# A change to a kernel

A Trainium2 kernel in Tile. Each change is traced through the code before it is run; then its result is given, and at the end why.

## The reference

~~~python
import numpy as np
import jax
import jax.numpy as jnp
def _softmax(x, axis=-1):
    return jax.nn.softmax(x, axis=axis)
def _gelu(x):
    return jax.nn.gelu(x, approximate=True)
def _silu(x):
    return jax.nn.silu(x)
def _sigmoid(x):
    return jax.nn.sigmoid(x)
def _layernorm(x, axis=-1, eps=1e-05):
    m = jnp.mean(x, axis=axis, keepdims=True)
    v = jnp.var(x, axis=axis, keepdims=True)
    return (x - m) / jnp.sqrt(v + eps)
def _scatter_add(tgt, idx, src, axis=0):
    return tgt.at[idx].add(src)
def _segment_sum(src, seg, n):
    return jax.ops.segment_sum(src, seg, n)
kernel_name = 'mk_macaron_d1_jaxref_r4_5a853a'
def setup_inputs(seed: int=0):
    np.random.seed(seed)
    _w = jnp.asarray
    def _L0_attn_setup():
        import jax, jax.numpy as jnp
        import numpy as np
        B, S, D, H = (2, 512, 256, 16)
        HD = D // H
        key = jax.random.key(seed)
        ks = jax.random.split(key, 5)
        return {'x': jax.random.normal(ks[0], (B, S, D), dtype=jnp.float32), 'qkv_w': jax.random.normal(ks[1], (3 * D, D), dtype=jnp.float32) * (1.0 / np.sqrt(D)), 'qkv_b': jax.random.normal(ks[2], (3 * D,), dtype=jnp.float32) * 0.02, 'proj_w': jax.random.normal(ks[3], (D, D), dtype=jnp.float32) * (1.0 / np.sqrt(D)), 'proj_b': jax.random.normal(ks[4], (D,), dtype=jnp.float32) * 0.02}
    _L0_attn_in = _L0_attn_setup()
    def _L0_ffn_setup():
        import jax, jax.numpy as jnp
        import numpy as np
        TOP_K = 4
        CAP_FACTOR = 4
        def swiglu(x, w1, w2, w3):
            return jax.nn.silu(x @ w1) * (x @ w3) @ w2
        key = jax.random.key(seed)
        ks = jax.random.split(key, 8)
        B, S, D, H, E = (2, 512, 256, 128, 32)
        Hs = 2 * H
        sd = lambda *sh: 1.0 / np.sqrt(sh[-2])
        x = jax.random.normal(ks[0], (B, S, D), dtype=jnp.float32)
        Wg = jax.random.normal(ks[1], (D, E), dtype=jnp.float32) * (1.0 / np.sqrt(D))
        W1 = jax.random.normal(ks[2], (E, D, H), dtype=jnp.float32) * (1.0 / np.sqrt(D))
        W3 = jax.random.normal(ks[3], (E, D, H), dtype=jnp.float32) * (1.0 / np.sqrt(D))
        W2 = jax.random.normal(ks[4], (E, H, D), dtype=jnp.float32) * (1.0 / np.sqrt(H))
        Ws1 = jax.random.normal(ks[5], (D, Hs), dtype=jnp.float32) * (1.0 / np.sqrt(D))
        Ws3 = jax.random.normal(ks[6], (D, Hs), dtype=jnp.float32) * (1.0 / np.sqrt(D))
        Ws2 = jax.random.normal(ks[7], (Hs, D), dtype=jnp.float32) * (1.0 / np.sqrt(Hs))
        return {'x': x, 'Wg': Wg, 'W1': W1, 'W2': W2, 'W3': W3, 'Ws1': Ws1, 'Ws2': Ws2, 'Ws3': Ws3}
    _L0_ffn_in = _L0_ffn_setup()
    _d = {'L0_attn_x': _L0_attn_in['x'], 'L0_attn_qkv_w': _L0_attn_in['qkv_w'], 'L0_attn_qkv_b': _L0_attn_in['qkv_b'], 'L0_attn_proj_w': _L0_attn_in['proj_w'], 'L0_attn_proj_b': _L0_attn_in['proj_b'], 'L0_ffn_Wg': _L0_ffn_in['Wg'], 'L0_ffn_W1': _L0_ffn_in['W1'], 'L0_ffn_W2': _L0_ffn_in['W2'], 'L0_ffn_W3': _L0_ffn_in['W3'], 'L0_ffn_Ws1': _L0_ffn_in['Ws1'], 'L0_ffn_Ws2': _L0_ffn_in['Ws2'], 'L0_ffn_Ws3': _L0_ffn_in['Ws3']}
    _x0 = _d['L0_attn_x']
    _d['L0_attn_x'] = jax.random.normal(jax.random.fold_in(jax.random.key(seed), 1), (1, 4096, 256), dtype=_x0.dtype)
    del _x0
    return _d
def reference(L0_attn_x, L0_attn_qkv_w, L0_attn_qkv_b, L0_attn_proj_w, L0_attn_proj_b, L0_ffn_Wg, L0_ffn_W1, L0_ffn_W2, L0_ffn_W3, L0_ffn_Ws1, L0_ffn_Ws2, L0_ffn_Ws3):
    def _L0_attn_ref(x, qkv_w, qkv_b, proj_w, proj_b):
        import jax, jax.numpy as jnp
        import numpy as np
        B, S, D, H = (2, 512, 256, 16)
        HD = D // H
        b, s, d = x.shape
        qkv = jnp.einsum('bsd,ed->bse', x, qkv_w) + qkv_b
        qkv = qkv.reshape(b, s, 3, H, HD)
        q = jnp.transpose(qkv[:, :, 0], (0, 2, 1, 3))
        k = jnp.transpose(qkv[:, :, 1], (0, 2, 1, 3))
        v = jnp.transpose(qkv[:, :, 2], (0, 2, 1, 3))
        scale = 1.0 / jnp.sqrt(jnp.asarray(HD, dtype=x.dtype))
        scores = jnp.einsum('bhqe,bhke->bhqk', q, k) * scale
        attn = jax.nn.softmax(scores, axis=-1)
        out = jnp.einsum('bhqk,bhke->bhqe', attn, v)
        out = jnp.transpose(out, (0, 2, 1, 3)).reshape(b, s, d)
        out = jnp.einsum('bsd,ed->bse', out, proj_w) + proj_b
        return out
    def _L0_ffn_ref(x, Wg, W1, W2, W3, Ws1, Ws2, Ws3):
        import jax, jax.numpy as jnp
        import numpy as np
        TOP_K = 4
        CAP_FACTOR = 4
        def swiglu(x, w1, w2, w3):
            return jax.nn.silu(x @ w1) * (x @ w3) @ w2
        B, S, D = x.shape
        E = Wg.shape[1]
        T = B * S
        xf = x.reshape(T, D)
        scores = jax.nn.softmax(xf @ Wg, axis=-1)
        weights, indices = jax.lax.top_k(scores, TOP_K)
        P = T * TOP_K
        pair_expert = indices.reshape(-1)
        pair_token = jnp.repeat(jnp.arange(T), TOP_K)
        pair_weight = weights.reshape(-1).astype(xf.dtype)
        C = CAP_FACTOR * P // E
        y = jnp.zeros_like(xf)
        for e in range(E):
            pos = jnp.nonzero(pair_expert == e, size=C, fill_value=P)[0]
            valid = pos < P
            safe = jnp.minimum(pos, P - 1)
            tok = jnp.where(valid, pair_token[safe], 0)
            w = jnp.where(valid, pair_weight[safe], 0.0)
            xg = xf[tok]
            out = swiglu(xg, W1[e], W2[e], W3[e]) * w[:, None]
            y = y.at[tok].add(out)
        z = swiglu(xf, Ws1, Ws2, Ws3)
        return (y + z).reshape(B, S, D)
    x = L0_attn_x
    x = x + 0.5 * _L0_ffn_ref(_layernorm(x, axis=-1), L0_ffn_Wg, L0_ffn_W1, L0_ffn_W2, L0_ffn_W3, L0_ffn_Ws1, L0_ffn_Ws2, L0_ffn_Ws3)
    x = x + _L0_attn_ref(_layernorm(x, axis=-1), L0_attn_qkv_w, L0_attn_qkv_b, L0_attn_proj_w, L0_attn_proj_b)
    x = x + 0.5 * _L0_ffn_ref(_layernorm(x, axis=-1), L0_ffn_Wg, L0_ffn_W1, L0_ffn_W2, L0_ffn_W3, L0_ffn_Ws1, L0_ffn_Ws2, L0_ffn_Ws3)
    return x
_drawn_inputs = setup_inputs
def setup_inputs(seed=0):
    import zlib
    import numpy as np
    out = dict(_drawn_inputs(seed))
    spreads = {}
    factors = {'L0_attn_proj_b': 3.162}
    for name, (base, spread) in spreads.items():
        noise = np.random.default_rng([zlib.crc32(name.encode()), seed]).standard_normal(out[name].shape)
        drawn = base * np.exp(spread * noise) if base else spread * noise
        out[name] = jnp.asarray(drawn.astype(out[name].dtype))
    for name, factor in factors.items():
        out[name] = (out[name] * factor).astype(out[name].dtype)
    return out
~~~

## The kernel

This version passes the check below. Parts that the changes do not touch are left out, as marked.

~~~python
from contextlib import ExitStack
import concourse.bass as bass
import concourse.tile as tile
from concourse import mybir
from concourse._compat import with_exitstack
from concourse.bass_isa import ReduceOp
from concourse.masks import make_identity, make_upper_triangular
F32 = mybir.dt.float32
I32 = mybir.dt.int32
U32 = mybir.dt.uint32
AF = mybir.ActivationFunctionType
ALU = mybir.AluOpType
AX = mybir.AxisListType
PSUM = bass.MemoryType.PSUM
DRAM = bass.MemoryType.DRAM
P = 128
T = 4096
D = 256
NT = T // P
NC = D // P
EPS = 1e-5
NH = 16
HD = 16
HP = 32
NG = NH * HP // P
HG = NH // NG
HV = HD + 1
QB = 512
QT = QB // P
NQB = T // QB
SCALE = 0.25
SAFE = 60.0
E = 32
K = 4
H = 128
# ... lines 36 to 42 stand in the diff
NSLOT = E * S0 + NOVMAX * BO
CLEARED = E * S0 + NOV * BO
LATER = (3, 4, 5, 6)
PIECES = 24
RW = D + 2 * K
KR = K + 1
BIG = float(1 << 20)
ORDERED = {getattr(mybir.EngineType, n) for n in ("PE", "Activation", "DVE", "SP")}
@with_exitstack
def kernel_body(
    ctx: ExitStack,
# ... lines 54 to 56 left out
    bqk: bass.AP,
    bv: bass.AP,
    wproj: bass.AP,
# ... lines 60 to 62 left out
    ws13: bass.AP,
    ws2: bass.AP,
    out: bass.AP,
):
    nc = tc.nc
    const = ctx.enter_context(tc.tile_pool(name="const", bufs=1))
    dram = ctx.enter_context(tc.tile_pool(name="dram", bufs=1, space=DRAM))
    x_in = x.rearrange("b (t p) d -> p (b t) d", p=P)
    x_out = out.rearrange("b (t p) d -> p (b t) d", p=P)
    xgs = [dram.tile([NSLOT + P, RW], F32, name=f"xg{i}") for i in range(2)]
    ys = dram.tile([NSLOT + T * KR, D], F32, name="ys")
    by_token = ys[NSLOT:, :].rearrange("(t p k) d -> p t k d", p=P, k=KR)
    x1 = dram.tile([T, D], F32, name="x1")
    x1_at = x1[:].rearrange("(t p) d -> p t d", p=P)
    xTd = dram.tile([len(LATER), P, NC * QB], F32, name="xTd")
    qd = dram.tile([NQB, NG // 2, 2 * HG, HV, QB], F32, name="qd")
    ident = const.tile([P, P], F32, name="ident")
    make_identity(nc, ident[:])
    before = const.tile([P, P], F32, name="before")
    make_upper_triangular(nc, before[:], val=1.0, diag=False)
    ones = const.tile([P, P], F32, name="ones")
    nc.gpsimd.memset(ones[:], 1.0)
    def iota(name, shape, pattern, base, step):
        t = const.tile(shape, F32, name=name)
        nc.gpsimd.iota(
            t[:], pattern, base=base, channel_multiplier=step, allow_small_or_imprecise_dtypes=True
        )
        return t
    iota_e = iota("iota_e", [P, E], [[1, E]], 0, 0)
    iota_b = iota("iota_b", [P, NOVMAX], [[1, NOVMAX]], 0, 0)
    iota_p = iota("iota_p", [P, 1], [[0, 1]], 0, 1)
# ... lines 94 to 118 stand in the diff
            st = pool.tile([P, 6], F32, tag="st", name="st")
            nc.vector.bn_stats(st[:], xt[:, i, :])
            nc.vector.bn_aggr(mv[:, i, :], st[:])
        ve = pool.tile([P, n], F32, tag="ve", name="ve")
        nc.vector.tensor_scalar(ve[:], mv[:, :, 1], EPS, None, ALU.add)
        r = pool.tile([P, n], F32, tag="r", name="r")
        r2 = pool.tile([P, n], F32, tag="r2", name="r2")
        nc.vector.tensor_scalar(
            r2[:].bitcast(I32), ve[:].bitcast(I32), 1, None, ALU.arith_shift_right
        )
        nc.vector.tensor_scalar(
            r[:].bitcast(I32), r2[:].bitcast(I32), -1.0, float(0x5F3759DF), ALU.mult, ALU.add
        )
        for _ in range(3):
            nc.vector.scalar_tensor_tensor(r2[:], r[:], -0.5, r[:], ALU.mult, ALU.mult)
            nc.vector.tensor_mul(r2[:], r2[:], ve[:])
            nc.vector.scalar_tensor_tensor(r[:], r2[:], 1.5, r[:], ALU.add, ALU.mult)
        yield
        if on_act:
            nc.vector.scalar_tensor_tensor(r2[:], mv[:, :, 0], -1.0, r[:], ALU.mult, ALU.mult)
        for i in range(n):
            if on_act:
                nc.scalar.activation(
                    xn[i], xt[:, i, :], AF.Identity, bias=r2[:, i : i + 1], scale=r[:, i : i + 1]
                )
            else:
                nc.vector.tensor_scalar(
                    xn[i], xt[:, i, :], mv[:, i, 0:1], r[:, i : i + 1], ALU.subtract, ALU.mult
                )
    def turned(pm, xn, n, xT, copy):
        for c in range(NC):
            for i0 in range(0, n, QT):
                tp = pm.tile([P, QB], F32, tag="m", name="tp")
                for i in range(QT):
                    nc.tensor.transpose(
                        tp[:, i * P : (i + 1) * P], xn[i0 + i][:, c * P : (c + 1) * P], ident[:]
                    )
# ... lines 156 to 165 stand in the diff
                t = keep.tile([P, m], F32, name=f"{name}{index}")
# ... lines 167 to 185 stand in the diff
            yield
            yield from turned(pm, rows, n, xT, self.copy)
            lg = pm.tile([P, n, E], F32, tag="m", name="lg")
            for t in range(n):
                for c in range(NC):
                    nc.tensor.matmul(
                        lg[:, t, :],
                        xT[:, c, t * P : (t + 1) * P],
                        wg_sb[:, c, :],
                        start=(c == 0),
                        stop=(c == NC - 1),
                    )
            red = tile([P, n], "red")
            sc = tile(shape, "sc")
            nc.vector.tensor_reduce(red[:], lg[:], AX.X, ALU.max)
# ... lines 201 to 204 left out
            nc.vector.tensor_reduce(den[:], sc[:], AX.X, ALU.add)
            nc.vector.reciprocal(den[:], den[:])
            nc.vector.tensor_tensor(sc[:], sc[:], over_e(den[:]), ALU.mult)
# ... lines 208 to 212 left out
            nc.vector.tensor_scalar(
                xr[:, :, D + K :], iota_y[:, :n, :], float(t0 * P * KR), None, ALU.add
            )
            idxf = xr[:, :, D : D + K]
            nc.vector.tensor_copy(idxf, idx[:, :, 0:K])
            yield
            hot = [tile(shape, f"hot{k}") for k in range(K)]
            mask = tile(shape, "mask")
            for k in range(K):
                nc.vector.tensor_tensor(
                    hot[k][:], over_t(iota_e[:]), over_e(idxf[:, :, k]), ALU.is_equal
# ... lines 224 to 238 left out
            nc.vector.tensor_copy(cum[:, 0, :], count[:])
# ... lines 240 to 253 left out
            begin, number, had = (self.given[:, i, ch, :] for i in range(3))
# ... lines 255 to 257 left out
            nc.vector.tensor_tensor_scan(end[:], ones[:, 0:E], number, total[:], ALU.mult, ALU.add)
# ... lines 259 to 262 left out
            nc.vector.tensor_scalar(
                anew[:], anew[:], float(BO), float(E * S0 - S0), ALU.mult, ALU.add
            )
            nc.vector.tensor_sub(anew[:], anew[:], shift[:])
            full = tile([P, E], "full")
            nc.vector.tensor_scalar(full[:], held[:], float(BO), float(S0), ALU.mult, ALU.add)
            behind = tile([P, E], "behind")
            nc.vector.tensor_sub(behind[:], shift[:], first[:])
            over = tile(shape, "over")
            nc.vector.tensor_scalar(over[:], pos[:], float(CAP), BIG, ALU.is_ge, ALU.mult)
            nc.vector.tensor_tensor(over[:], over[:], over_t(first[:]), ALU.add)
            step = tile(shape, "step")
            nc.vector.scalar_tensor_tensor(
                step[:], pos[:], float(S0), over_t(behind[:]), ALU.is_ge, ALU.mult
# ... lines 277 to 279 left out
            nc.vector.tensor_tensor(step[:], step[:], over_t(anew[:]), ALU.mult)
# ... lines 281 to 284 left out
            nc.vector.tensor_add(shift[:], shift[:], full[:])
            nc.vector.tensor_copy(held[:], need[:])
            yield
            slot = tile([P, n, K], "slot")
            for k in range(K):
                nc.vector.tensor_mul(hot[k][:], hot[k][:], pos[:])
                nc.vector.tensor_reduce(slot[:, :, k], hot[k][:], AX.X, ALU.add)
            beyond = tile([P, n, K], "beyond")
            nc.vector.tensor_scalar(beyond[:], slot[:], BIG, -BIG, ALU.is_ge, ALU.mult)
            nc.vector.tensor_add(self.sidx[:, chunk, :], slot[:], beyond[:])
            nc.vector.tensor_scalar(beyond[:], slot[:], BIG, 0.5, ALU.is_lt, ALU.mult)
            nc.vector.tensor_mul(self.wk[:, chunk, :], top[:, :, 0:K], beyond[:])
            group = f"scatter{self.index}"
            for t in range(n):
                for k in range(K):
                    ins = nc.gpsimd.indirect_dma_start(
                        out=self.xg[:],
                        out_offset=bass.IndirectOffsetOnAxis(
                            ap=self.sidx[:, t0 + t, k : k + 1], axis=0
                        ),
                        in_=xr[:, t, :],
                        in_offset=None,
                    ).ins
                    tc.declare_no_dep(ins, group=group, reason="rows of their own")
                    tc.add_to_no_dep_group(group, ins)
# ... lines 310 to 316 stand in the diff
                    for j in range(2):
                        ps = pm.tile([P, QB], F32, tag="m", name="sh_ps")
                        h0 = j * HS + hc * P
                        for c in range(NC):
                            nc.tensor.matmul(
                                ps[:],
                                ws13_sb[:, c, h0 : h0 + P],
                                xT[:, c, i0 * P : (i0 + QT) * P],
                                start=(c == 0),
                                stop=(c == NC - 1),
                            )
                        if j == 0:
                            th = pool.tile([P, QB], F32, tag="th", name="th")
                            nc.scalar.activation(th[:], ps[:], AF.Tanh, scale=0.5)
                            nc.vector.scalar_tensor_tensor(
                                u[:], th[:], 1.0, ps[:], ALU.add, ALU.mult
# ... lines 333 to 336 left out
                for i in range(0, QT, 2):
                    o = pm.tile([P, 2, D], F32, tag="m", name="so")
                    for j in range(2):
                        for hc in range(nh):
                            nc.tensor.matmul(
                                o[:, j, :],
                                hT[:, hc, (i + j) * P : (i + j + 1) * P],
                                ws2_sb[:, hc, :],
                                start=(hc == 0),
                                stop=(hc == nh - 1),
                            )
                    t = i0 + i
                    nc.vector.scalar_tensor_tensor(
# ... lines 350 to 357 stand in the diff
            for hc in range(nh):
                pair = []
                for j in range(2):
                    ps = pm.tile([P, QB], F32, tag="m", name="sh_ps")
                    h0 = j * HS + hc * P
                    for c in range(NC):
                        nc.tensor.matmul(
                            ps[:],
                            ws13_sb[:, c, h0 : h0 + P],
                            xT[:, c, :],
                            start=(c == 0),
                            stop=(c == NC - 1),
                        )
                    pair.append(ps)
                th = pool.tile([P, QB], F32, tag="th", name="th", bufs=2 * bufs - 2)
# ... lines 373 to 375 left out
            hT = pool.tile([P, nh, QB], F32, tag="shT", name="shT", bufs=bufs)
            for hc, (th, h1, h3) in enumerate(made):
                u = pool.tile([P, QB], F32, tag="u", name="u")
                nc.vector.scalar_tensor_tensor(u[:], th[:], 1.0, h1[:], ALU.add, ALU.mult)
                nc.vector.tensor_mul(hT[:, hc, :], u[:], h3[:])
            yield
            for i in range(0, QT, 2):
                o = pm.tile([P, 2, D], F32, tag="m", name="so")
                for j in range(2):
                    for hc in range(nh):
                        nc.tensor.matmul(
                            o[:, j, :],
                            hT[:, hc, (i + j) * P : (i + j + 1) * P],
                            ws2_sb[:, hc, :],
                            start=(hc == 0),
                            stop=(hc == nh - 1),
                        )
                part = xt[:, i : i + 2, :]
                nc.vector.scalar_tensor_tensor(part, o[:], 0.25, part, ALU.mult, ALU.add)
            nc.sync.dma_start(by_token[:, t0 : t0 + QT, K, :], xt)
            yield
        def low(self, pool):
            least = pool.tile([P, 1], F32, name="least", bufs=1)
            nc.vector.tensor_reduce(least[:], self.count[:], AX.X, ALU.min)
            flag = pool.tile([P, 1], I32, name="low", bufs=1)
# ... lines 401 to 407 stand in the diff
                at[:],
                [[0, E], [P, n]],
                base=0,
                channel_multiplier=1,
                allow_small_or_imprecise_dtypes=True,
            )
            row = pool.tile(shape, F32, name="low_row", bufs=1)
            nc.gpsimd.iota(
                row[:],
                [[S0, E], [P, n]],
# ... lines 418 to 421 left out
            count = self.count[:].unsqueeze(2).to_broadcast(shape)
            nc.vector.tensor_tensor(at[:], at[:], count, ALU.is_lt)
            nc.vector.tensor_scalar(at[:], at[:], float(NSLOT), None, ALU.mult)
            nc.vector.tensor_add(row[:], row[:], at[:])
            away = pool.tile([P, 1], F32, name="low_away", bufs=1)
            nc.vector.tensor_scalar(away[:], iota_p[:], float(NSLOT), None, ALU.add)
# ... lines 428 to 431 left out
            for i in range(E * n):
                nc.gpsimd.indirect_dma_start(
                    out=self.xg[:],
# ... lines 435 to 438 left out
        def experts(self, low=None):
            if low is not None:
                few = nc.values_load(low[0:1, 0:1], min_val=0, max_val=1)
                with tc.If(few > 0), tc.tile_pool(name="low", bufs=1) as pool:
                    self.clear_low(pool)
            with (
                tc.tile_pool(name=f"expert{self.index}", bufs=3, reuse_waits="tile") as pool,
                tc.tile_pool(name=f"ps_t{self.index}", bufs=2, space=PSUM) as ps_t,
                tc.tile_pool(name=f"ps_h{self.index}", bufs=4, space=PSUM) as ps_h,
                tc.tile_pool(name=f"ps_o{self.index}", bufs=2, space=PSUM) as ps_o,
            ):
                ps = (ps_t, ps_h, ps_o)
                with tc.manual_schedule(engines=ORDERED):
                    blocks = []
                    for e in range(E):
                        blocks.append(("expert", e))
                        blocks += [
                            ("more", b) for b in range(e * NOV // E, (e + 1) * NOV // E)
                        ]
                    self.run_blocks(blocks, pool, ps)
                    large = nc.values_load(self.more[0:1, 0:1], min_val=0, max_val=1)
                    with tc.If(large > 0):
                        self.clear_rest(pool, ps_t, self.halves)
                        self.run_blocks([("more", b) for b in range(NOV, NOVMAX)], pool, ps)
        def share_out(self, pool, pm, scratch):
            def tile(n, name, dtype=F32, pool=pool):
                name = f"{name}_{self.index}"
                return pool.tile([P, n], dtype, tag=name, name=name, bufs=1)
# ... lines 467 to 481 left out
            nch = P // E
# ... lines 483 to 511 left out
        def clear_rest(self, pool, ps_t, halves):
            nch = P // E
# ... lines 514 to 552 left out
        def run_blocks(self, blocks, pool, ps):
# ... lines 554 to 557 left out
            def rows(i):
# ... lines 559 to 587 left out
        def load_rows(self, kind, i, pool):
# ... lines 589 to 595 left out
            rows = self.xg[r : r + n * P, :].rearrange("(p i) d -> p i d", p=P)
# ... lines 597 to 600 left out
        def turn(self, b, pool, ps_t):
            n, xb = b["n"], b["xb"]
            xT = pool.tile([P, NC, S0], F32, tag="xT", name="xT", bufs=2)
# ... lines 604 to 624 left out
            b["xT"], b["toi"] = xT, toi
        def first_half(self, b, pool, ps_h):
            w, xT, n = b["w"], b["xT"], b["n"]
            h = []
            for j in range(2):
                ps = ps_h.tile([P, S0], F32, tag="h", name="h")
                for c in range(NC):
                    nc.tensor.matmul(
                        ps[:, : n * P],
                        w[:, (j * NC + c) * H : (j * NC + c + 1) * H],
                        xT[:, c, : n * P],
                        start=(c == 0),
                        stop=(c == NC - 1),
                    )
                h.append(ps)
            s1 = pool.tile([P, S0], F32, tag="s1", name="s1", bufs=2)
            nc.scalar.activation(s1[:, : n * P], h[0][:, : n * P], AF.Silu)
            hT = pool.tile([P, S0], F32, tag="hT", name="hT", bufs=2)
            nc.vector.tensor_mul(hT[:, : n * P], s1[:, : n * P], h[1][:, : n * P])
            b["hT"] = hT
        def second_half(self, b, pool, ps_o):
            w2, hT, n = b["w"][:, 2 * NC * H :], b["hT"], b["n"]
            yb = pool.tile([P, S0 // P, D], F32, tag="yb", name="yb", bufs=6)
            group = f"send{self.index}"
            for i0 in range(0, n, 2):
                m = min(2, n - i0)
                o = ps_o.tile([P, 2, D], F32, tag="o", name="o")
                for i in range(m):
                    nc.tensor.matmul(
                        o[:, i, :], hT[:, (i0 + i) * P : (i0 + i + 1) * P], w2, start=True, stop=True
                    )
                if i0 % 4:
                    nc.scalar.copy(yb[:, i0 : i0 + m, :], o[:, :m, :])
                else:
                    nc.vector.tensor_copy(yb[:, i0 : i0 + m, :], o[:, :m, :])
            for i in range(n):
# ... lines 661 to 666 left out
                tc.declare_no_dep(ins, group=group, reason="rows of their own")
                tc.add_to_no_dep_group(group, ins)
        def finished(self, pool, t, xt):
            y = pool.tile([P, KR, D], F32, tag="y", name="y")
            nc.sync.dma_start(y[:], by_token[:, t, :, :])
            self.add_up(y, t, xt)
        def add_up(self, y, t, xt):
            for k in range(K):
                nc.vector.scalar_tensor_tensor(
                    xt,
                    y[:, k, :],
                    self.wk[:, t, k : k + 1],
                    y[:, K, :] if k == 0 else xt,
                    ALU.mult,
# ... lines 681 to 687 stand in the diff
            tc.manual_schedule(engines=ORDERED),
        ):
# ... lines 690 to 732 stand in the diff
                        h * QT,
                        pool,
                        pm,
                    )
            half = halves()
            late = []
            def finish():
# ... lines 740 to 754 stand in the diff
                next(two, None)
                if ch + 2 < nch:
# ... lines 757 to 764 stand in the diff
                next(it)
                next(it)
                finish()
                late.append(it)
            finish()
        return flag
    def projections(layer, side):
        keep, kT, v = side
        norm = keep.tile([P, 2, NQB], F32, name="norm")
        sums = keep.tile([P, NC, NQB], F32, name="sums")
        with (
            tc.tile_pool(name="proj", bufs=2, reuse_waits="tile") as pool,
            tc.tile_pool(name="ps_p", bufs=8, space=PSUM) as pm,
            tc.manual_schedule(engines=ORDERED),
        ):
            wqk_sb = pool.tile([P, NC, 2, NG // 2, P], F32, name="wqk_sb", bufs=1)
            for cc in range(NC):
                for a in range(2):
                    for g in range(NG):
                        h, i = divmod(g, 2)
                        first_col = (a * NG + g) * P
                        nc.scalar.dma_start(
                            wqk_sb[:, cc, a, h].rearrange("p (j i d) -> p i j d", j=HG, i=2)[:, i],
                            wqkv[
                                cc * P : (cc + 1) * P, first_col : first_col + P
                            ].rearrange("p (j r) -> p j r", j=HG)[:, :, :HD],
# ... lines 791 to 793 left out
            nc.vector.stream_shuffle(
                swapped[:], bqk_sb[:], [(r + HD) % HP for r in range(HP)]
            )
            by_half = "p (a h i) -> p a h i"
            first_bias = bqk_sb[:].rearrange(by_half, a=2, i=2)[:, :, :, 0]
            second_bias = swapped[:].rearrange(by_half, a=2, i=2)[:, :, :, 1]
            high_half = pool.tile([P, 1], F32, name="high_half", bufs=1)
            nc.vector.tensor_scalar(high_half[:], low_half[:], -1.0, 1.0, ALU.mult, ALU.add)
            nc.vector.tensor_scalar(bias_sb[:], first_bias, low_half[:], None, ALU.mult)
            nc.vector.scalar_tensor_tensor(
                bias_sb[:], second_bias, high_half[:], bias_sb[:], ALU.mult, ALU.add
            )
            one_row = pool.tile([P, 1], F32, name="one_row", bufs=1)
            nc.vector.tensor_scalar(one_row[:], behind[:], SCALE, None, ALU.mult)
            wv_sb = pool.tile([P, NC, NH, HD], F32, name="wv_sb", bufs=1)
            for c in range(NC):
                nc.scalar.dma_start(
                    wv_sb[:, c],
                    wqkv[c * P : (c + 1) * P, 2 * NG * P :].rearrange(
                        "p (h r) -> p h r", r=HP
                    )[:, :, :HD],
                )
            bv_sb = pool.tile([1, NH, HD], F32, name="bv_sb", bufs=1)
            nc.scalar.dma_start(bv_sb[:], bv.rearrange("o (h r) -> o h r", r=HP)[:, :, :HD])
            bproj_sb = pool.tile([P, D], F32, name="bproj_sb", bufs=1)
            nc.scalar.dma_start(bproj_sb[:], bproj.to_broadcast([P, D]))
            nc.vector.memset(v[:, :, :, HD : HD + 1], 1.0)
# ... lines 821 to 825 left out
            def begin(c):
                xt = pool.tile([P, QT, D], F32, tag="x", name="xt")
# ... lines 828 to 832 left out
                rows = [xn[:, i, :] for i in range(QT)]
# ... lines 834 to 887 left out
            def values(c, xT):
                for t in range(0, QT, 2):
# ... lines 890 to 906 left out
                    t0 = c * QT + t
# ... lines 908 to 913 left out
            rows = begin(0)
            for c in range(NQB):
                xT = pool.tile([P, NC, QB], F32, tag="xT", name="xT")
# ... lines 917 to 928 left out
                if c + 1 < NQB:
                    rows = begin(c + 1)
# ... lines 931 to 970 left out
            shift = small.tile([P, 1], F32, name="shift")
            nc.vector.tensor_scalar(shift[:], top[:, 0:1], -1.0, SAFE, ALU.mult, ALU.add)
            nc.vector.tensor_scalar(shift[:], shift[:], 0.0, -4 * SAFE, ALU.min, ALU.max)
            low = small.tile([P, 1], F32, name="low")
# ... lines 975 to 977 left out
            flag = small.tile([P, 1], I32, name="flag")
# ... lines 979 to 985 left out
    def take_maxima(kT):
        with (
            tc.tile_pool(name="maxima", bufs=2, reuse_waits="tile") as pool,
            tc.tile_pool(name="ps_x", bufs=3, space=PSUM) as ps_x,
        ):
            for b in range(NQB):
                for g in range(NG):
                    q = pool.tile([P, QB], F32, tag="q", name="q")
                    nc.vector.memset(q[:], 0.0)
                    read_queries(q, b, g)
                    most = pool.tile([P, QB], F32, tag="most", name="most")
                    for t in range(QT):
                        neg = pool.tile([P, P], F32, tag="neg", name="neg")
                        nc.gpsimd.memset(neg[:], 0.0)
                        for j in range(HG):
                            rows = slice(j * HP, (j + 1) * HP)
                            part = pool.tile([P, NQB // 2], F32, tag="part", name="part")
                            for i in range(NQB // 2):
                                ps = ps_x.tile([P, 2, QB], F32, tag="s", name="max_ps")
                                for a in range(2):
                                    k0 = (2 * i + a) * QB
                                    nc.tensor.matmul(
                                        ps[:, a, :],
                                        q[rows, t * P : (t + 1) * P],
                                        kT[rows, g, k0 : k0 + QB],
                                        start=True,
                                        stop=True,
                                    )
                                nc.vector.tensor_reduce(
                                    part[:, i : i + 1], ps[:], AX.XY, ALU.max
                                )
                            col = j * HP + HD
                            nc.vector.tensor_reduce(
                                neg[:, col : col + 1], part[:], AX.X, ALU.max, negate=True
                            )
                        tp = ps_x.tile([P, P], F32, tag="m", name="neg_ps", bufs=1)
                        nc.tensor.transpose(tp[:], neg[:], ident[:])
                        cols = slice(t * P, (t + 1) * P)
                        nc.vector.tensor_copy(most[:, cols], tp[:])
                    for j in range(HG):
                        r = j * HP + HD
                        nc.sync.dma_start(
                            qd[b, g // 2, 2 * j + g % 2, HD : HD + 1, :], most[r : r + 1, :]
                        )
    class Banks:
        RING = 6
        def __init__(self, pool):
            self.all = pool.tile([P, self.RING + 2, QB], F32, name="banks")
            self.next = 0
            self.turn = 0
            self.over = False
            self.lent = 0
# ... lines 1038 to 1041 left out
        def tile(self, shape, dtype, tag, name):
            self.lent = 1
            if self.over:
                self.next = (self.next + 1) % (self.RING + 2)
            bank = self.all[:, self.next if self.over else self.other(), :]
            n = 1
            for m in shape[1:]:
                n *= m
            names = "abcd"[: len(shape) - 1]
            sizes = dict(zip(names, shape[1:]))
            return bank[:, :n].rearrange(f"p ({' '.join(names)}) -> p {' '.join(names)}", **sizes)
# ... lines 1053 to 1069 left out
    def attention(layer, kT, v, shift, keep):
        steps = [(b, g, t) for b in range(NQB) for g in range(NG) for t in range(NT)]
        later = {}
        qs, xs, outs = {}, {}, {}
        with (
            tc.tile_pool(name="attend", bufs=2, reuse_waits="tile") as pool,
            tc.tile_pool(name="ps_a", bufs=1, space=PSUM) as ps_a,
            tc.manual_schedule(engines=ORDERED),
        ):
# ... lines 1079 to 1093 left out
            def scores(b, g, t):
                banks, runs = pm.scores()
                q = qs[b, g]
                for j in range(HG):
                    rows = slice(j * HP, (j + 1) * HP)
# ... lines 1099 to 1159 left out
            def front(b):
# ... lines 1161 to 1165 left out
                def both():
                    xt = xs[b]
# ... lines 1168 to 1200 left out
            for n, (b, g, t) in enumerate(steps):
                if t == 0 and n + NT < len(steps):
                    nb, ng, _ = steps[n + NT]
# ... lines 1204 to 1220 left out
            def half(b, xt, xT):
# ... lines 1222 to 1231 left out
            def go_on(b, pieces=1):
                for _ in range(pieces):
                    next(halves[b])
# ... lines 1235 to 1237 left out
            route = layer.route(last, xs[last], pool, pm)
            next(route)
            next(route)
            go_on(last - 1)
            go_on(LATER[0])
            for _ in range(NC + 1):
                next(route)
            go_on(LATER[0])
            go_on(LATER[1])
            for _ in range(3):
                next(route)
            go_on(LATER[0])
            for _ in range(2):
                next(route)
            half(last, xs[last][:], layer.xT)
            rest = [*LATER[1:-1], last]
            go_on(rest[0])
            layer.share_out(keep, pm, pool)
            for b, after in zip(rest, rest[1:]):
                go_on(after, 2)
                go_on(b)
            go_on(rest[-1])
    of_head = const.tile([P, HG, HP // HG], F32, name="of_head")
    nc.gpsimd.memset(of_head[:], 1.0)
    for base, step, sign in ((0, -HP, 1), (HD - 1, HP, -1)):
        nc.gpsimd.affine_select(
            of_head[:],
            of_head[:],
            pattern=[[step, HG], [0, HP // HG]],
# ... lines 1267 to 1271 left out
    of_both = const.tile([P, 2, HG, HP // HG], F32, name="of_both")
    nc.gpsimd.memset(of_both[:], 1.0)
    for base, step, sign in ((0, -1, 1), (HD - 1, 1, -1)):
        nc.gpsimd.affine_select(
            of_both[:],
            of_both[:],
            pattern=[[step * HD, 2], [step * HP, HG], [0, HP // HG]],
# ... lines 1279 to 1283 left out
    of_half = of_both[:].rearrange("p i j r -> p (i j r)")
    rows = const.tile([P, HG], F32, name="rows")
    nc.gpsimd.memset(rows[:], 1.0 / SCALE)
    nc.gpsimd.affine_select(
        rows[:],
        rows[:],
        pattern=[[-HP, HG]],
        compare_op=ALU.is_equal,
        fill=0.0,
# ... lines 1293 to 1316 stand in the diff
        tc.manual_schedule(engines=ORDERED),
    ):
        ready = []
        for t in range(NT):
            xt = pool.tile([P, D], F32, tag="x", name="xt")
            layer.finished(pool, t, xt[:])
            ready.append(xt)
            if t >= 4:
                nc.scalar.dma_start(x_out[:, t - 4, :], ready[t - 4][:])
        for t in range(NT - 4, NT):
            nc.scalar.dma_start(x_out[:, t, :], ready[t][:])
_OUTS = [((1, T, D), "float32")]
def _laid_out(np, i):
    w = np.zeros((3, NH, HP, D), np.float32)
    w[:, :, :HD] = i["L0_attn_qkv_w"].reshape(3, NH, HD, D)
    b = np.zeros((3, NH, HP), np.float32)
    b[:, :, :HD] = i["L0_attn_qkv_b"].reshape(3, NH, HD)
    b[1:, :, HD] = 1.0
    pw = np.zeros((NH, HP, D), np.float32)
    pw[:, :HD] = i["L0_attn_proj_w"].T.reshape(NH, HD, D)
    def by_partition(a):
        return a.reshape(E, NC, P, H).transpose(0, 2, 1, 3).reshape(E, P, NC * H)
    return {
        "x": i["L0_attn_x"],
        "wqkv": w.reshape(3 * NH * HP, D).T,
        "bqk": b[:2].reshape(2 * NG, P).T,
        "bv": b[2].reshape(1, NH * HP),
        "wproj": pw.reshape(NH * HP, D),
        "bproj": i["L0_attn_proj_b"].reshape(1, D),
# ... lines 1346 to 1348 left out
        ).reshape(E * P, 2 * NC * H + D),
        "ws13": np.concatenate([i["L0_ffn_Ws1"], i["L0_ffn_Ws3"]], axis=1),
        "ws2": i["L0_ffn_Ws2"],
    }
def kernel(**inputs):
# ... lines 1354 to 1361 left out
    for name, a in laid_out.items():
        a = _np.ascontiguousarray(a)
        arrays[f"in_{name}_dram"] = a
        args.append(
            nc.dram_tensor(
                f"in_{name}_dram", a.shape, _mybir.dt.from_np(a.dtype), kind="ExternalInput"
            ).ap()
        )
    for i, (shape, dtype) in enumerate(_OUTS):
        dt = _mybir.dt.from_np(_np.dtype(dtype))
        args.append(nc.dram_tensor(f"out_{i}_dram", shape, dt, kind="ExternalOutput").ap())
# ... lines 1373 to 1377 left out
~~~

## The check

Each version is built for the chip and then run in the instruction-level simulator with its race detector on. The run must end, and the outputs must be finite and agree with the reference within bounds. A version can fail by a data race, a semaphore race, a deadlock, NaN or inf, wrong values, a read of memory that it has not written, or a refusal by the build. The simulator fills memory that was never written with NaN and refuses most reads of bytes that still belong to an earlier tile. Tile gives a tile its slot at its first write; tiles of one tag take their slots in the order in which the code first writes them, while other ready work may be reordered; a deadlock over slots is found when the kernel is built. The race detector takes semaphore waits and drains, with what follows from them, as order. Queue order serves between TensorE's matmuls and transposes, except in the row-tile case below; on another engine it does not order a compute instruction's write after an earlier compute instruction's read, whatever the distance. It also counts as data races, when nothing orders them, two engines on one PSUM bank and 32-partition quadrant, reads included; two matmuls from different row tiles of one tiling mode into one bank and quadrant; and two Pool instructions in which different Q7 cores both read or both write the same 16 partitions, the cores being counted from each operand's start partition. A wait on an engine's compute instruction covers its earlier compute instructions. Most reads of SBUF or PSUM bytes last written under another tensor's name are refused, padding included.

## Change 1, to the kernel above

~~~diff
--- before.py
+++ after.py
@@ -36,7 +36,7 @@
 HS = 256
 CAP = 4 * T * K // E
 S0 = 512
-LOW = 256
+LOW = 320
 BO = 128
 NOV = 24
 NOVMAX = 112
@@ -94,25 +94,28 @@
     iota_s = iota("iota_s", [P, S0 // P], [[1, S0 // P]], 0, S0 // P)
     iota_y = iota("iota_y", [P, 2 * QT, K], [[P * KR, 2 * QT], [1, K]], NSLOT, KR)
     first = const.tile([P, E], F32, name="first")
-    nc.vector.tensor_scalar(first[:], iota_e[:], float(S0), None, ALU.mult)
     zeros = const.tile([P, RW], F32, name="zeros")
     nc.vector.memset(zeros[:], 0.0)
     wg_sb = const.tile([P, NC, E], F32, name="wg_sb")
     nc.scalar.dma_start(wg_sb[:], wg.rearrange("(c p) e -> p c e", p=P))
     ws13_sb = const.tile([P, NC, 2 * HS], F32, name="ws13_sb")
-    nc.scalar.dma_start(ws13_sb[:], ws13.rearrange("(c p) h -> p c h", p=P))
     ws2_sb = const.tile([P, HS // P, D], F32, name="ws2_sb")
-    nc.scalar.dma_start(ws2_sb[:], ws2.rearrange("(c p) d -> p c d", p=P))
     wproj_sb = const.tile([P, NG // 2, D], F32, name="wproj_sb")
-    for i in range(2):
-        for j in range(HG):
-            r = j * HP + i * HD
-            nc.scalar.dma_start(
-                wproj_sb[r : r + HD, :, :],
-                wproj.rearrange("(h i j r) d -> i j r h d", i=2, j=HG, r=HP)[i, j, :HD],
-            )
     bqk_sb = const.tile([P, 2 * NG], F32, name="bqk_sb")
-    nc.scalar.dma_start(bqk_sb[:], bqk)
+    behind = const.tile([P, 1], F32, name="behind")
+    low_half = const.tile([P, 1], F32, name="low_half")
+    def load_shared():
+        nc.sync.dma_start(ws13_sb[:], ws13.rearrange("(c p) h -> p c h", p=P))
+        nc.sync.dma_start(ws2_sb[:], ws2.rearrange("(c p) d -> p c d", p=P))
+    def load_rest():
+        for i in range(2):
+            for j in range(HG):
+                r = j * HP + i * HD
+                nc.sync.dma_start(
+                    wproj_sb[r : r + HD, :, :],
+                    wproj.rearrange("(h i j r) d -> i j r h d", i=2, j=HG, r=HP)[i, j, :HD],
+                )
+        nc.sync.dma_start(bqk_sb[:], bqk)
     def normalize(pool, xt, xn, n, on_act=False):
         mv = pool.tile([P, n, 2], F32, tag="mv", name="mv")
         for i in range(n):
@@ -156,10 +159,10 @@
                 copy(xT[:, c, i0 * P : (i0 + QT) * P], tp[:])
                 yield
     class Layer:
-        def __init__(self, index, keep, n, copy):
-            self.index, self.n, self.copy = index, n, copy
+        def __init__(self, index, keep, sizes, copy):
+            self.index, self.sizes, self.copy = index, sizes, copy
             self.xg = xgs[index]
-            self.nch = NT // n
+            self.nch = -(-len(sizes) // (P // E)) * (P // E)
             self.wk = keep.tile([P, NT, K], F32, name=f"wk{index}")
             self.sidx = keep.tile([P, NT, K], I32, name=f"sidx{index}")
             for name, m in (("count", E), ("held", E), ("total", 1), ("shift", E)):
@@ -167,19 +170,22 @@
                 nc.vector.memset(t[:], 0.0)
                 setattr(self, name, t)
             self.given = keep.tile([P, 3, self.nch, E], F32, name=f"given{index}")
+            if len(sizes) < self.nch:
+                nc.vector.memset(self.given[:, :, len(sizes) :, :], 0.0)
         def route(self, ch, xt, pool, pm):
-            n, t0 = self.n, ch * self.n
+            n, t0 = self.sizes[ch], sum(self.sizes[:ch])
+            alike = self.sizes.count(n)
             count, held, total, shift = self.count, self.held, self.total, self.shift
             chunk = slice(t0, t0 + n)
             shape = [P, n, E]
             def tile(shape, name, dtype=F32, bufs=1):
-                return pool.tile(shape, dtype, tag=name, name=name, bufs=bufs)
+                return pool.tile(shape, dtype, tag=f"{name}{n}", name=name, bufs=bufs)
             def over_e(a):
                 return a.unsqueeze(2).to_broadcast(shape)
             def over_t(a):
                 return a.unsqueeze(1).to_broadcast(shape)
-            xr = tile([P, n, RW], "xr", bufs=3 if self.index == 0 else 2)
-            xT = tile([P, NC, n * P], "xT", bufs=self.nch if self.index == 0 else 1)
+            xr = tile([P, n, RW], "xr", bufs=min(3, alike) if self.index == 0 else 2)
+            xT = tile([P, NC, n * P], "xT", bufs=alike if self.index == 0 else 1)
             self.xT = xT
             rows = [xr[:, i, 0:D] for i in range(n)]
             yield from normalize(pool, xt, rows, n, on_act=self.index == 0)
@@ -310,7 +316,7 @@
             yield
         def shared(self, ch, xt, xT, pool, pm):
             nh = HS // P
-            for i0 in range(0, self.n, QT):
+            for i0 in range(0, self.sizes[ch], QT):
                 hT = pool.tile([P, nh, QB], F32, tag="shT", name="shT")
                 for hc in range(nh):
                     u = pool.tile([P, QB], F32, tag="u", name="u")
@@ -350,8 +356,8 @@
                         xt[:, t : t + 2, :], o[:], 0.25, xt[:, t : t + 2, :], ALU.mult, ALU.add
                     )
                     yield
-            t0 = ch * self.n
-            nc.sync.dma_start(by_token[:, t0 : t0 + self.n, K, :], xt[:])
+            t0 = sum(self.sizes[:ch])
+            nc.sync.dma_start(by_token[:, t0 : t0 + self.sizes[ch], K, :], xt[:])
         def shared_half(self, xt, xT, t0, pool, pm, bufs=3):
             nh = HS // P
             made = []
@@ -401,7 +407,7 @@
             nc.vector.tensor_scalar(flag[:], least[:], float(LOW), None, ALU.is_lt)
             return flag
         def clear_low(self, pool):
-            n = LOW // P
+            n = -(-LOW // P)
             shape = [P, E, n]
             at = pool.tile(shape, F32, name="at", bufs=1)
             nc.gpsimd.iota(
@@ -681,7 +687,6 @@
                     ALU.add,
                 )
     def first_front(layer, keep):
-        n = layer.n
         with (
             tc.tile_pool(name="front", bufs=2) as pool,
             tc.tile_pool(name="ps_f", bufs=8, space=PSUM) as pm,
@@ -690,43 +695,48 @@
             rows = 8
             zero = pool.tile([P, rows * RW], F32, name="zero", bufs=1)
             nc.vector.memset(zero[:], 0.0)
-            nch = layer.nch
+            sizes = layer.sizes
+            nch = len(sizes)
             xts = [
-                pool.tile([P, n, D], F32, tag="x", name="xt", bufs=nch) for _ in range(nch)
+                pool.tile([P, n, D], F32, tag=f"x{n}", name="xt", bufs=sizes.count(n))
+                for n in sizes
             ]
             def load(ch, m):
-                for i in range(0, n, m):
-                    t = ch * n + i
+                for i in range(0, sizes[ch], m):
+                    t = sum(sizes[:ch]) + i
                     nc.sync.dma_start(xts[ch][:, i : i + m, :], x_in[:, t : t + m, :])
             load(0, 2)
-            load(1, n)
+            load(1, sizes[1])
             xg = xgs[0]
             for e in range(E):
                 nc.sync.dma_start(
-                    xg[e * S0 + LOW : (e + 1) * S0, :].rearrange("(p r) d -> p (r d)", p=P),
-                    zero[:, : (S0 - LOW) // P * RW],
-                )
+                    xg[e * S0 + LOW : (e + 1) * S0, :].rearrange("(p r) d -> p (r d)", p=P // 2),
+                    zero[: P // 2, : (S0 - LOW) // (P // 2) * RW],
+                )
+                if e == E // 4:
+                    load(2, sizes[2])
             for r in range(E * S0, CLEARED, rows * P):
                 nc.sync.dma_start(
                     xg[r : r + rows * P, :].rearrange("(p r) d -> p (r d)", p=P), zero[:]
                 )
-            for ch in range(2, nch):
-                load(ch, n)
-            nc.sync.dma_start(
-                qd[:].rearrange("b h k r q -> (b h k) r q")[:, HD, :], zero[:, :QB]
-            )
+            load_shared()
+            for ch in range(3, nch):
+                load(ch, sizes[ch])
+            load_rest()
+            nc.sync.dma_start(qd[:].rearrange("b h k r q -> (b h k) r q")[:, HD, :], zero[:, :QB])
             routes = [layer.route(ch, xts[ch], pool, pm) for ch in range(nch)]
             xTs = []
             def go_on(ch, pieces):
                 for _ in range(pieces):
                     next(routes[ch])
-            turns = NC * n // QT
+            def turns(ch):
+                return NC * sizes[ch] // QT
             def norm(ch):
                 go_on(ch, 2)
                 xTs.append(layer.xT)
             def halves():
-                for h in range(NT // QT):
-                    ch, i = divmod(h, n // QT)
+                places = [(ch, i) for ch, n in enumerate(sizes) for i in range(n // QT)]
+                for h, (ch, i) in enumerate(places):
                     yield layer.shared_half(
                         xts[ch][:, i * QT : (i + 1) * QT, :],
                         xTs[ch][:, :, i * QB : (i + 1) * QB],
@@ -740,15 +750,17 @@
                 while late:
                     next(late.pop(0))
             norm(0)
-            go_on(0, turns)
+            go_on(0, turns(0))
+            nc.vector.tensor_scalar(first[:], iota_e[:], float(S0), None, ALU.mult)
             norm(1)
             for ch in range(nch):
                 go_on(ch, 1)
                 if ch + 1 < nch:
-                    go_on(ch + 1, turns)
+                    go_on(ch + 1, turns(ch + 1))
                 finish()
                 go_on(ch, 2)
-                one, two = (next(half), next(half)) if ch > 0 else (iter(()), iter(()))
+                m = (0, 0, 1, 2, 2)[ch]
+                one, two = [next(half) if i < m else iter(()) for i in range(2)]
                 next(one, None)
                 go_on(ch, 3)
                 next(one, None)
@@ -757,8 +769,9 @@
                     norm(ch + 2)
                 next(one, None)
                 next(two, None)
-                if ch > 0:
+                if m > 1:
                     late.append(two)
+            sum_rows()
             flag = layer.low(keep)
             layer.share_out(keep, pm, pool)
             for it in half:
@@ -1293,24 +1306,26 @@
         base=-HD,
         channel_multiplier=1,
     )
-    behind = const.tile([P, 1], F32, name="behind")
-    nc.vector.tensor_reduce(behind[:], rows[:], AX.X, ALU.add)
-    low_half = const.tile([P, 1], F32, name="low_half")
-    nc.vector.tensor_reduce(low_half[:], of_head[:, :, 0], AX.X, ALU.add)
-    with tc.tile_pool(name="keep0", bufs=1) as keep:
-        layer = Layer(0, keep, 2 * QT, nc.scalar.copy)
-        low = first_front(layer, keep)
-        layer.experts(low)
-        side = ctx.enter_context(tc.tile_pool(name="side", bufs=1, side="right"))
-        with tc.tile_pool(name="kv", bufs=1, side="right", reuse_waits="tile") as kv:
+    def sum_rows():
+        nc.vector.tensor_reduce(behind[:], rows[:], AX.X, ALU.add)
+        nc.vector.tensor_reduce(low_half[:], of_head[:, :, 0], AX.X, ALU.add)
+    with ExitStack() as later:
+        with tc.tile_pool(name="keep0", bufs=1) as keep:
+            layer = Layer(0, keep, [QT, QT, 2 * QT, 2 * QT, 2 * QT], nc.scalar.copy)
+            low = first_front(layer, keep)
+            layer.experts(low)
+            side = ctx.enter_context(tc.tile_pool(name="side", bufs=1, side="right"))
+            kv = later.enter_context(
+                tc.tile_pool(name="kv", bufs=1, side="right", reuse_waits="tile")
+            )
             kT = kv.tile([P, NG, T], F32, name="kT")
             v = kv.tile([P, NT, NH, HV], F32, name="v")
             shift, flag = projections(layer, (side, kT, v))
-            large = nc.values_load(flag[0:1, 0:1], min_val=0, max_val=1)
-            with tc.If(large > 0):
-                take_maxima(kT)
-            layer = Layer(1, side, QT, nc.vector.tensor_copy)
-            attention(layer, kT, v, shift, side)
+        large = nc.values_load(flag[0:1, 0:1], min_val=0, max_val=1)
+        with tc.If(large > 0):
+            take_maxima(kT)
+        layer = Layer(1, side, [QT] * NQB, nc.vector.tensor_copy)
+        attention(layer, kT, v, shift, side)
     layer.experts()
     with (
         tc.tile_pool(name="last", bufs=6, reuse_waits="tile") as pool,
~~~

### Trace

1. The diff, hunk by hunk.
- `LOW` goes from 256 to 320.
- `first`, `ws13_sb`, `ws2_sb`, `wproj_sb`, `bqk_sb` are still declared in `const` but written later; `behind` and `low_half` are declared early. Two loaders issue on `nc.sync`.
- `Layer` takes `sizes`; `nch` is rounded up to a multiple of 4; unused chunks of `given` are zeroed.
- `route` takes n and t0 per chunk, tags become `f"{name}{n}"`, and the buffer counts of `xr` and `xT` change.
- `shared` uses `sizes[ch]`.
- `clear_low` rounds n up.
- `first_front`: x tags by size, load order, 64-partition zero writes, the `halves` schedule, `sum_rows()`.
- The tail: `keep0` closes before `take_maxima` and attention; `kv` moves to an ExitStack.

2. Zeroing with `LOW` = 320. Each expert writes rows e*512+320 to e*512+511, which is 192 rows. With p=64 this gives r=3, or 3*264 = 792 elements per partition. The source is `zero[:64, :792]`, inside 8*264 = 2112. The shapes match at e=0, at e=16 (8512 to 8703) and at e=31 (16192 to 16383). The overflow rows 16384 to 19455 take three writes of 1024 rows.

3. Do rows below 320 always get a value? `flag` is set when the least count is under 320. If it is clear, each expert filled rows 0 to 319. If it is set, `clear_low` runs with n = 3, so `at` covers 0 to 383 and rows are e*512+128j+p. Rows with `at` below the count gain NSLOT and are turned away, by `away` = NSLOT+p, inside the NSLOT+P rows. Rows 320 to 383 at or above the count are zeroed a second time, with the same value. Some of the lines doing the minimum are left out, but they follow n. No hole remains.

4. Late constants. `first` is read in `route` at `over_t(first[:])`, past the yield after `idxf`. The order is `norm(0)` (two yields: one in normalize, one after it), `go_on(0, turns(0))` with turns = 2*4/4 = 2 (the two yields of `turned`), then the write of `first`, then `norm(1)`, then `go_on(0, 1)`. The first read comes after the write in program order, so Tile tracks it as a normal dependency. `ws13_sb` and `ws2_sb` are loaded before any shared half is started; `wproj_sb` and `bqk_sb` before the projections.

5. Is `wproj_sb` fully written? r = 32j+16i with j in 0..3 and i in 0..1 covers 0, 16, ..., 112, each 16 partitions, so all 128. `behind` is read at `one_row` and `low_half` at `high_half`, both in `projections`; `sum_rows()` runs inside `first_front`, before it. Does `rows = 8` in `first_front` capture the name? `sum_rows` is defined in `kernel_body`, so it sees the `const` tile `rows`, and it is defined before `first_front` is called. The `behind` in `route` is a local. Both reductions are VectorE on SBUF.

6. Chunks. `sizes` = [4, 4, 8, 8, 8], sum 32 = NT. t0 is 0, 4, 8, 16, 24. `nch` = ceil(5/4)*4 = 8. `given` chunks 5, 6, 7 are zeroed by `memset(self.given[:, :, len(sizes) :, :], 0.0)`, and chunks 0..4 are written by `route`. `iota_y[:, :n, :]` has 8 rows, enough for n=8, and `float(t0 * P * KR)` uses the token start. Layer 1 has eight chunks and no padding. The body of `share_out` that reads `given` is left out; layer 1 had 8 chunks before as well, and a padded chunk has number 0, which claims no block. Nothing printed contradicts this.

7. Loads. `load(0,2)` fills 0..3 in two DMAs, `load(1,4)` fills 4..7, `load(2,8)` is issued once at e=8, and chunks 3 and 4 follow. All five x tiles are written before their own `norm`. Tags `x4` with 2 buffers and `x8` with 3 hold exactly as many tiles as there are.

8. Slots in `route`. `xr4` has min(3,2) = 2 and `xr8` min(3,3) = 3, so no `xr` slot is reused. `xT4` has 2 and `xT8` 3, all kept for the halves. Temporaries with one buffer: chunk ch finishes its `go_on(ch, 3)` before `go_on(ch+1, 1)` starts, while `norm(ch+2)` only makes `xr`, `xT` and the normalize tiles. Normalize tiles share a tag at sizes 4 and 8, and a tag is sized to its largest tile. No circular wait appears.

9. Halves. `places` is (0,0), (1,0), (2,0), (2,1), (3,0), (3,1), (4,0), (4,1): eight, and half h begins at tile 4h in each case. m = 0, 0, 1, 2, 2 takes halves 0; 1, 2; 3, 4; the last loop takes 5, 6, 7.
- At ch=2, `one` gets three nexts and is complete; `two` is an empty iterator and is not put in `late`.
- At ch=3, `one` (half 1) gets three; `two` (half 2) gets two and the third in `finish()` at ch=4.
- At ch=4, half 4 goes late and is finished in the last loop after the first two nexts of half 5.
- The last `finish()` ends half 7.
Every half reaches its `by_token` DMA. `xTs[3]`, first needed at ch=4, exists from `norm(3)` at ch=1. The in-place add to `xt` comes after the chunk was normalized.

10. Ring pressure in that schedule. At most two halves are between stages, taking 2 `th` each against 4 buffers, and `shT` has 3. PSUM tag `m` still has 8 banks, and lg is at most 8*32*4 = 1024 bytes. No bank is newly shared between engines.

11. Space in `front`. x stays 32 KiB. `xT` is 2*4 + 3*8 = 32 KiB, unchanged. `xr` rises from 25344 to 33792 bytes. Temporaries of n=4 add 512 bytes each for perhaps a dozen, near 7 KiB in all with the small ones. The growth is some 16 KiB; against about 208 KiB usable per partition (the Trainium skill, SBUF) the visible parts do not reach the limit, but several tiles are left out, so the total cannot be formed.

12. Tail. Is anything of `keep0` used after it closes? `low` is consumed by `experts(low)`. Attention takes `kT`, `v` and `side`, and a new `Layer(1, side, ...)`; `norm` and `sums` come from `side`. `shift` and `flag` come from `small`, whose creation is left out, but `projections` receives only `side`, not `keep0`. `kv` and `side` stand on the right side, `keep0` on the left, so closing `keep0` first keeps each stack in order. `kv` closes before `layer.experts()`, as before. Attention's pool may now reuse `keep0`'s bytes, after tile releases that Tile orders.

13. Tag change in attention. Route tiles are now named `xT4`, `xr4` and so on. If another tile in `attend` used tag `xT`, it would no longer share with it, costing a few KiB; closing `keep0` gives back several. The lines are left out. Removed names: every printed use of `self.n` or `layer.n` is replaced.

14. Weighing. No printed line gives a race, an unwritten read or a wrong index. The remaining risks are space in `front` or `attend` and the unseen reader of the padded `given`. The riskiest new access is `experts` reading rows 256 to 319 of each expert, no longer zeroed up front; it is closed by `float(LOW), None, ALU.is_lt` together with `n = -(-LOW // P)`. The forecast is a pass.

Verdict before the run: it passes the check (chance of passing: 80 in 100).

### Result

The version passed the check. It also gave the right result on a Trainium2 chip.

## Why change 1 passed

A near version produced NaN or inf:

~~~text
NonfiniteError: qd_65 has 512 nan elements, 5.88235294117647%
~~~

From that version to this one:

~~~diff
--- before.py
+++ after.py
@@ -724,4 +724,5 @@
                 load(ch, sizes[ch])
             load_rest()
+            nc.sync.dma_start(qd[:].rearrange("b h k r q -> (b h k) r q")[:, HD, :], zero[:, :QB])
             routes = [layer.route(ch, xts[ch], pool, pm) for ch in range(nch)]
             xTs = []
~~~

The easiest place to break is row `HD` of `qd`, the one row beyond the 16 rows of each head. `qd` is `[NQB, NG // 2, 2 * HG, HV, QB]` = [8, 2, 8, 17, 512]. The printed writers of row 16 are the zero DMA in `first_front` and the DMA in `take_maxima`, which runs only under `tc.If(large > 0)`. With the flag clear, only the zero DMA fills it.

The change removes that DMA from its old place and issues it again after `load_rest()`. Its view has 8*2*8 = 128 rows, matching the 128 partitions of `zero[:, :QB]`; `zero` has 8*264 = 2112 columns, all set by `nc.vector.memset(zero[:], 0.0)`. It comes before the projections and attention in program order, so Tile can order the later accesses of `qd` after it.

The near version lacks exactly this line. Its message gives 512 NaN elements, 5.88235%, so the access has 8704 = 17*512 elements: one head's block with row 16 unwritten. The rule, that unwritten memory is NaN, comes from the check. The reader is likely a query load in attention; its lines are left out and the message does not name it.

The trace in hindsight. The forecast was right. Steps 2 to 9 carried it, by recounting the zeroed rows, the late constants, the chunk sizes and the eight halves. One risk was missed: no step mentions the moved `qd` zero DMA, the line that the near run shows to be needed. Step 14 instead names rows 256 to 319 as the riskiest access.

Step 3 rested partly on left-out lines of `clear_low`, step 6 on the left-out body of `share_out`, and steps 11 to 13 on left-out tiles. The pass settles that the pools fit and that the padded chunks of `given` do no harm on the tested inputs. It does not show that the `clear_low` or `take_maxima` branches ran.

To carry over. When a change moves initialising DMAs of a DRAM scratch tensor, list every row that is later read and confirm that a write still covers it on every path that reads it, since a write inside `tc.If` does not count when the branch is skipped.
